# Flamingo block: gated convolutional cross-attention followed by a quantised gated feed-forward

A Trainium2 kernel in raw Bass, and a series of changes to it. Each change is traced through the code, then its result is given.

The kernel walks 32 heads in 8 groups of 4, and while one group goes through attention, the feed-forward of the group before it runs in the same slots. The sync engine loads context rows, input rows, Toeplitz taps and per-head factors into small rings and stores finished rows. PE transposes, convolves and multiplies by the weights, with ACT, DVE and Pool producing scaled rows, pair products, row statistics and per-row scalars. Many buffers have two or four slots chosen by head, group or feed-forward unit. Counting semaphores, one per kind of event or per slot and mostly compared against counts derived from the head or group number, order the accesses between the engines.

## The inputs

The reference program's inputs, by name, type and shape:

~~~text
x: float32 [16, 256, 512]
ctx_2048: float32 [16, 256, 512]
g_xattn: float32 [1]
g_ffn: float32 [1]
L0_xattn_ssm_kernel: float32 [32, 512]
L0_xattn_D: float32 [32]
L0_ffn_gate_up_packed: int32 [2816, 64]
L0_ffn_gate_up_scales: float16 [4, 2816]
L0_ffn_down_packed: int32 [512, 176]
L0_ffn_down_scales: float16 [11, 512]
~~~

## The kernel

This version passes the check below. Parts that the changes do not touch are left out, as marked.

~~~python
from contextlib import ExitStack
import concourse.bass as bass
from concourse import mybir
F32 = mybir.dt.float32
F16 = mybir.dt.float16
I32 = mybir.dt.int32
ALU = mybir.AluOpType
ACT = mybir.ActivationFunctionType
AX_X = mybir.AxisListType.X
RMAX = bass.bass_isa.ReduceOp.max
P = 128
BATCH, CHANNELS, L = 16, 256, 512
HD = 8
HEADS = CHANNELS // HD
LB = L // P
QUAD = 4
GROUPS = HEADS // QUAD
ROWS = QUAD * P
INNER = 1408
IC = INNER // P
GU = 2 * IC
HALF = HD * 8
EXT = HALF + 32
PAIRS = 4 * HALF + 32
ZW = 96
WORDS = 16
LN_EPS = 1e-5
RMS_EPS = 1e-6
UNITS = 2 * IC + 3 * QUAD
DOWN_PARTS = (range(0, 4), range(4, 8), range(8, IC))
SLOTS = [[] for _ in range(UNITS + 2)]
# ... lines 32 to 44 left out
BATCHES = [(0, 0, 6), (0, 6, 6), (0, 12, 6), (0, 18, 4), (1, 0, 2), (1, 2, 2)]
PIECES = []
# ... lines 47 to 50 left out
class Group:
    def __init__(self, number, halved, parity):
        self.n, self.halved, self.parity = number, halved, parity
    def next(self):
        return Group(self.n + 1, self.halved + self.parity, 1 - self.parity)
    def prev(self):
        return Group(self.n - 1, self.halved - 1 + self.parity, 1 - self.parity)
    def head(self, q):
        return self.n * QUAD + q
    def uses(self, q, ring):
        return self.n * (QUAD // ring) + q // ring
def static_group(n):
    return Group(n, n // 2, n % 2)
def wait(eng, sem, count):
    if not isinstance(count, int) or count > 0:
        eng.wait_ge(sem, count)
def flamingo_block(nc, x, ctx, g_xattn, g_ffn, taps, skip, gu_packed, gu_scales, dn_packed, dn_scales,
                   identity, out):
    with ExitStack() as es:
        def sb(name, shape, dt):
            return es.enter_context(nc.sbuf_tensor(name, shape, dt))
        def ps(name, shape, dt=F32):
            return es.enter_context(nc.psum_tensor(name, shape, dt))
        def sem(name):
            return es.enter_context(nc.semaphore(name))
        toeplitz = nc.dram_tensor("toeplitz_taps", [HEADS, 2, P + L], F16, kind="Internal").ap()
        tap_scale = nc.dram_tensor("tap_scale", [HEADS, 1], F32, kind="Internal").ap()
# ... lines 78 to 93 left out
        z2 = sb("z2", [P, 2, 2, HALF], F32)
        z_wrap = sb("z_wrap", [P, 2, 24], F32)
        o_cols = sb("o_cols", [P, 2, LB, P], F32)
        bn = sb("bn", [P, 2, 6], F32)
        head_small = sb("head_small", [P, 4, 17], F32)
        tap_factor = sb("tap_factor", [P, 2, QUAD], F32)
        x1 = sb("x1", [P, 2, QUAD, L], F32)
        xn_rows = sb("xn_rows", [P, L], F32)
        xn_cols = sb("xn_cols", [P, 2, 2, LB, ROWS], F16)
        silu_g = sb("silu_g", [P, 2, ROWS], F32)
        h32 = sb("h32", [P, 2, ROWS], F32)
        h = sb("h", [P, 2, IC, ROWS], F16)
        square = sb("square", [P, 2, L], F32)
        tile_small = sb("tile_small", [P, 2, 4], F32)
        const = sb("const", [P, 24], F32)
        k_small = sb("k_small", [HEADS, 8], F32)
        scale_gu = sb("scale_gu", [P, GU * LB], F16)
        scale_dn = sb("scale_dn", [P, LB * IC], F16)
        kp = silu_g[0:HEADS].rearrange("p a s -> p (a s)")[:, 0:P + L]
        kp_split = h32[0:HEADS].rearrange("p a s -> p (a s)")[:, 0:P + L].bitcast(F16).rearrange(
            "p (a s) -> p a s", a=2)
        x1_words = x1[:, :, :, :].rearrange("p a q l -> p (a q l)").bitcast(I32)
        n_gu, n_dn = GU * LB * WORDS, LB * IC * WORDS
        packed_gu, packed_dn = x1_words[:, 0:n_gu], x1_words[:, n_gu:n_gu + n_dn]
        diag = x1_words[:, n_gu + n_dn:n_gu + n_dn + 4 * 4 * P // 2].bitcast(F16).rearrange(
            "p (w j o) -> p w j o", w=4, j=4)
        VW = 6 * LB * WORDS
# ... lines 121 to 126 left out
        (MINUS_HALF, TANH_X, TANH_F, MAX_W, MAX_D, PEAK_W, PEAK_D, POW_W, POW_D, REC_W, REC_D, NORM_W, NORM_D,
         GATE_S, H_S, INV, INV2, EPS3) = range(18)
        def col(n):
            return const[:, n:n + 1]
        pair_bank = [[ps("gate0", [P, ROWS]), ps("up0", [P, ROWS])], [ps("gate1", [P, ROWS]), ps("up1", [P, ROWS])]]
# ... lines 132 to 165 left out
        y_done, squared, mean_square, y_rs, y_scale, out_ready = (
            sem("y_done"), sem("squared"), sem("mean_square"), sem("y_rs"), sem("y_scale"), sem("out_ready"))
        def small(q, c, n=1):
            return head_small[:, q % 4, c:c + n]
        def program(group_program, lead):
            lead()
            group_program(static_group(0), True, False, False)
            return group_program
        PAIRED = (GROUPS - 2) // 2
        def run_groups(eng, group_program):
            group_program(static_group(0), True, False, False)
            with eng.Fori(0, PAIRED) as turn:
                group_program(Group(turn * 2 + 1, turn, 1), True, True, False)
                group_program(Group(turn * 2 + 2, turn + 1, 0), True, True, False)
            group_program(static_group(GROUPS - 1), True, True, True)
            group_program(static_group(GROUPS), False, True, True)
        block = es.enter_context(nc.Block())
        @block.sync
        def _(sp):
            def rows_of(tensor, grp, q, half):
                if isinstance(grp.n, int):
                    channels = slice(grp.head(q) * HD, grp.head(q) * HD + HD)
                else:
                    channels = bass.ds(grp.n * (QUAD * HD) + q * HD, HD)
                return tensor[8 * half:8 * half + 8, channels, :].rearrange("b i l -> i b l")
            def load_c(grp, q):
                wait(sp, c_rows_ready, grp.head(q) - 1)
                for half in range(2):
                    sp.dma_start(c_in[64 * half:64 * half + 64, q % 2, :],
                                 rows_of(ctx, grp, q, half)).then_inc(c_loaded[q % 2], 16)
            def load_x(grp, q):
                wait(sp, x1_ready, grp.head(q) - 3)
                for half in range(2):
                    sp.dma_start(x_in[64 * half:64 * half + 64, q % 4, :],
                                 rows_of(x, grp, q, half)).then_inc(x_loaded[q % 4], 16)
            def load_taps(grp, q):
                wait(sp, conv_done, grp.head(q) * LB - LB)
                if isinstance(grp.n, int):
                    first = toeplitz[grp.head(q):grp.head(q) + 1, 0, 1:1 + L]
                else:
                    first = toeplitz[bass.ds(grp.n * QUAD + q, 1), 0, 1:1 + L]
                windows = bass.AP(tensor=first.tensor, offset=first.offset, ap=[[1, P], [P + L, 2], [1, L]])
                sp.dma_start(t_in[:, q % 2, :, :], windows).then_inc(t_loaded[q % 2], 16)
            def load_factor(grp):
                if isinstance(grp.n, int):
                    first = tap_scale[grp.head(0):grp.head(0) + QUAD, 0:1]
                else:
                    first = tap_scale[bass.ds(grp.n * QUAD, QUAD), 0:1]
                everywhere = bass.AP(tensor=first.tensor, offset=first.offset, ap=[[0, P], [1, QUAD]])
                sp.dma_start(tap_factor[:, grp.parity, :], everywhere).then_inc(factor_loaded[grp.parity], 16)
            def store(grp, q):
                sp.wait_ge(out_ready, grp.head(q) + 2)
                for half in range(2):
                    sp.dma_start(rows_of(out, grp, q, half),
                                 x1[64 * half:64 * half + 64, grp.parity, q, :]).then_inc(stored[grp.parity], 16)
            def one_group(grp, attention, feed, last):
                for t in range(UNITS + 2):
                    for stage, q, *_n in SLOTS[t] if attention else []:
                        if stage == "load_ct":
                            if not (last and q + 1 >= QUAD):
                                load_taps(grp, q + 1)
                            if not (last and q + 3 >= QUAD):
                                load_c(grp, q + 3)
                        elif stage == "load_x" and not (last and q + 3 >= QUAD):
                            load_x(grp, q + 3)
                            if q == 0 and not last:
                                load_factor(grp.next())
                    if feed and t >= 27 and (t - 27) % 3 == 0:
                        store(grp.prev(), (t - 27) // 3)
                if feed:
                    store(grp.prev(), QUAD - 1)
            for n in range(2):
                sp.sem_inc(stored[n], 16)
            sp.wait_ge(zeroed, 1)
            sp.dma_start(kp[:, P:], taps).then_inc(k_loaded, 16)
            sp.dma_start(k_small[:, 0:1], skip).then_inc(k_loaded, 16)
            first = static_group(0)
            load_c(first, 0)
            load_x(first, 0)
            sp.dma_start(ident[:, :], identity).then_inc(small_in, 16)
            sp.dma_start(const[:, TANH_X:TANH_X + 1], g_xattn.partition_broadcast(P)).then_inc(small_in, 16)
            sp.dma_start(const[:, TANH_F:TANH_F + 1], g_ffn.partition_broadcast(P)).then_inc(small_in, 16)
            sp.dma_start(scale_gu[:, :], gu_scales).then_inc(scales_in, 16)
            sp.dma_start(scale_dn[:, :], dn_scales).then_inc(scales_in, 16)
            sp.dma_start(packed_gu[:, :], gu_packed).then_inc(w_loaded, 16)
            sp.dma_start(packed_dn[:, :], dn_packed).then_inc(w_loaded, 16)
            load_c(first, 1)
            load_x(first, 1)
            load_x(first, 2)
            sp.wait_ge(k_step, 7)
            sp.dma_start(toeplitz, kp_split[:, :, :]).then_inc(taps_stored, 16)
            sp.dma_start(tap_scale, k_small[:, 3:4]).then_inc(taps_stored, 16)
            sp.wait_ge(taps_stored, 32)
            load_factor(first)
            load_taps(first, 0)
            load_c(first, 2)
            run_groups(sp, one_group)
            for n in range(2):
                sp.wait_ge(stored[n], 2 * 16 * QUAD * (GROUPS // 2) + 16)
        @block.tensor
        def _(pe):
            def turn(bank, src, done):
                for b in range(LB):
                    mm = pe.transpose(bank[:, P * b:P * b + P], src[:, b], ident[:, :])
                mm.then_inc(done, 1)
            def turned_out_before(grp, q):
                return grp.head(q) - (1 if q == 1 else 2)
            def turned_in_before(grp, q, last):
                ahead = 3 if q < QUAD - 1 else 2
                return grp.head(min(q + ahead, QUAD) if last else q + ahead)
            def turn_c(grp, q):
                wait(pe, c_cols_ready, grp.head(q) * 2)
                wait(pe, x1_ready, turned_out_before(grp, q))
                pe.wait_ge(c_rows_ready, grp.head(q) + 1)
                turn(turn_a, c_scaled[:, :].rearrange("p (b t) -> p b t", b=LB), c_turned)
            def turn_q(grp, q):
                wait(pe, q_cols_ready, grp.head(q) * 2)
                wait(pe, xn_lo, turned_out_before(grp, q))
                pe.wait_ge(q_rows_ready, grp.head(q) + 1)
                turn(turn_b, q_rows[:, :].rearrange("p (b t) -> p b t", b=LB), q_turned)
            def turn_out(grp, q, last):
                pe.wait_ge(c_cols_ready, turned_in_before(grp, q, last) * 2)
                wait(pe, x1_ready, grp.head(q))
                pe.wait_ge(o_ready, (grp.head(q) + 1) * LB)
                turn(turn_a, o_cols[:, q % 2], out_turned)
            def turn_x(grp, q, last):
                pe.wait_ge(q_cols_ready, turned_in_before(grp, q, last) * 2)
                wait(pe, xn_lo, grp.head(q))
                pe.wait_ge(xn_rows_ready, grp.head(q) + 1)
                turn(turn_b, xn_rows[:, :].rearrange("p (b t) -> p b t", b=LB), xn_turned)
# ... lines 296 to 310 left out
            def products(bank, steps):
                for k, (sta, mov) in enumerate(steps):
                    pe.matmul(bank, sta(0), mov(0), start=(k == 0), stop=False)
                    pe.matmul(bank, sta(0), mov(1), start=False, stop=False)
                    mm = pe.matmul(bank, sta(1), mov(0), start=False, stop=(k == len(steps) - 1))
                return mm
# ... lines 317 to 349 left out
            def one_group(grp, attention, feed, last):
                for t in range(UNITS):
                    for stage, q, *n in SLOTS[t] if attention else []:
                        if stage == "conv":
                            conv(grp, q, n[0])
                        elif stage == "turn_c" and not (last and q >= QUAD):
                            turn_c(grp, q)
                        elif stage == "turn_q" and not (last and q >= QUAD):
                            turn_q(grp, q)
                        elif stage == "turn_out":
                            turn_out(grp, q, last)
                        elif stage == "turn_x":
                            turn_x(grp, q, last)
                    if feed and t < 2 * IC:
                        gate_or_up(grp.prev(), t // 2, t % 2)
                    elif feed:
                        down(grp.prev(), (t - 2 * IC) // 3, (t - 2 * IC) % 3)
# ... lines 367 to 383 left out
        def _(act):
            def scale_c(grp, q):
                wait(act, c_turned, grp.head(q))
                act.wait_ge(c_recip, grp.head(q) + 1)
                act.activation(c_scaled[:, :].rearrange("p (b t) -> p b t", b=LB)[:, :, ::-1],
                               c_in[:, q % 2, :].rearrange("p (b t) -> p b t", b=LB),
                               ACT.Copy, scale=small(q, CREC)).then_inc(c_rows_ready, 1)
            def make_q(grp, q):
                wait(act, q_turned, grp.head(q))
                act.wait_ge(q_affine, grp.head(q) + 1)
                act.activation(q_rows[:, :], x_in[:, q % 4, :], ACT.Identity, scale=small(q, QS),
                               bias=small(q, QB)).then_inc(q_rows_ready, 1)
            def extend(dst, bank, done, scale):
                src = bank[:, :].rearrange("p (g c) -> p g c", c=HALF)
                act.activation(dst[:, :, 0:HALF], src, ACT.Copy, scale=scale).then_inc(done, 1)
                act.activation(dst[:, :, HALF:EXT], src[:, :, 0:EXT - HALF], ACT.Copy, scale=scale).then_inc(done, 1)
            def take_c(grp, q):
                wait(act, pairs_ready, grp.head(q) * 4)
                act.wait_ge(c_turned, grp.head(q) + 1)
                extend(c_cols, turn_a, c_cols_ready, 32.0)
            def take_q(grp, q):
                wait(act, z_filled, (grp.head(q) - 1) * LB * 3)
                act.wait_ge(q_turned, grp.head(q) + 1)
                extend(q_cols[:, q % 2], turn_b, q_cols_ready, 1.0)
            def pairs_high(grp, q, n):
                if n == 0:
                    wait(act, conv_done, (grp.head(q) - 1) * LB)
                act.wait_ge(pairs_ready, grp.head(q) * 4 + 2 * n + 2)
                act.activation(pair_hi[:, q % 2, 4 * n:4 * n + 4, :], pair32[:, 4 * n:4 * n + 4, :],
                               ACT.Copy).then_inc(pairs_hi, 1)
            def normalise(grp, q):
                wait(act, xn_turned, grp.head(q))
                act.wait_ge(xn_affine, grp.head(q) + 1)
                act.activation(xn_rows[:, :].rearrange("p (b k m) -> p b m k", b=LB, k=4),
                               x1[:, grp.parity, q, :].rearrange("p (b m k) -> p b m k", b=LB, k=4),
                               ACT.Identity, scale=small(q, RS2),
                               bias=small(q, QB2)).then_inc(xn_rows_ready, 1)
            def x_high(grp, q):
                act.wait_ge(xn_turned, grp.head(q) + 1)
                act.activation(xn_cols[:, grp.parity, 0, :, q * P:q * P + P],
                               turn_b[:, :].rearrange("p (b r) -> p b r", b=LB), ACT.Copy).then_inc(xn_hi, 1)
            def silu(grp, u):
                f = grp.n * IC
                if u >= 2:
                    act.wait_ge(h_ready, f + u - 1)
                act.wait_ge(gate_done, f + u + 1)
                act.activation(silu_g[:, u % 2, :], pair_bank[u % 2][0][:, :], ACT.Silu,
                               scale=col(GATE_S)).then_inc(silu_done, 1)
            def h_high(grp, u):
                f = grp.n * IC
                act.wait_ge(h_ready, f + u + 1)
                act.activation(h[:, 0, u, :], h32[:, u % 2, :], ACT.Copy).then_inc(h_hi, 1)
            def square_y(grp, s):
                if s >= 2:
                    act.wait_ge(mean_square, grp.head(s) - 1)
                act.wait_ge(y_done, grp.head(s) + 1)
                act.activation(square[:, s % 2, :], y_bank[s % 2][:, :], ACT.Square,
                               scale=L ** -0.5, accum_out=tile_small[:, s % 2, 0:1]).then_inc(squared, 2)
            def one_group(grp, attention, feed, last):
                for t in range(UNITS + 2):
                    if feed:
                        if t % 2 == 1 and t < 2 * IC:
                            silu(grp.prev(), t // 2)
                        if t % 2 == 0 and 2 <= t <= 2 * IC:
                            h_high(grp.prev(), t // 2 - 1)
                        if t >= 25 and (t - 25) % 3 == 0:
                            square_y(grp.prev(), (t - 25) // 3)
                    for stage, q, *n in SLOTS[t] if attention else []:
                        if last and q >= QUAD:
                            continue
                        if stage == "turn_c":
                            take_c(grp, q)
                        elif stage == "turn_q":
                            take_q(grp, q)
                        elif stage == "pairs":
                            pairs_high(grp, q, n[0])
                        elif stage == "turn_out":
                            normalise(grp, q)
                        elif stage == "turn_x":
                            x_high(grp, q)
                        elif stage == "stats":
                            scale_c(grp, q)
                            make_q(grp, q)
            act.wait_ge(small_in, 48)
            act.activation(col(TANH_X), col(TANH_X), ACT.Tanh).then_inc(tanh_done, 1)
            act.activation(col(TANH_F), col(TANH_F), ACT.Tanh).then_inc(tanh_done, 1)
            first = static_group(0)
            scale_c(first, 0)
            make_q(first, 0)
            act.wait_ge(w_small, 10)
            for w, (batch, is_down, tile, c0, nc_) in enumerate(PIECES):
                act.wait_ge(w_turned, w + 1)
                dst = w_dn[:, 0, c0:c0 + nc_, tile * P:tile * P + P] if is_down else w_gu[:, 0, :, tile * P:tile * P + P]
                act.activation(dst, w_bank[w % 4][:, 0:nc_ * P].rearrange("p (c o) -> p c o", o=P), ACT.Copy,
                               scale=col(NORM_D if is_down else NORM_W)).then_inc(w_hi, 1)
            take_c(first, 0)
            take_q(first, 0)
            pairs_high(first, 0, 0)
            pairs_high(first, 0, 1)
            scale_c(first, 1)
            make_q(first, 1)
            run_groups(act, one_group)
        @block.gpsimd
        def _(pool):
            def row_scalars(grp, q):
                n = grp.head(q)
                pool.wait_ge(var_ready, 2 * n + 2)
                pool.tensor_tensor(small(q, RS), small(q, VE), col(MINUS_HALF), ALU.pow).then_inc(rs_ready, 1)
                if q % 4 == 0:
                    home = grp if q == 0 else grp.next()
                    pool.wait_ge(factor_loaded[home.parity], (home.halved + 1) * 16)
                pool.wait_ge(c_recip, n + 1)
                parity = grp.parity if q < QUAD else 1 - grp.parity
                pool.tensor_tensor(small(q, RF), small(q, CPOW), tap_factor[:, parity, q % 4:q % 4 + 1],
                                   ALU.mult).then_inc(row_factor, 1)
                pool.wait_ge(rs_ready, n + 1)
                pool.tensor_tensor(small(q, QS), small(q, RS), small(q, CPOW), ALU.mult).then_inc(q_scale, 1)
                pool.wait_ge(q_scale, n + 1)
                pool.tensor_tensor(small(q, QB), small(q, NEG), small(q, QS), ALU.mult).then_inc(q_affine, 1)
            def norm_scalars(grp, q):
                n = grp.head(q)
                pool.wait_ge(var2_ready, 2 * n + 2)
                pool.tensor_tensor(small(q, RS2), small(q, VE2), col(MINUS_HALF), ALU.pow).then_inc(rs2_ready, 1)
                pool.wait_ge(rs2_ready, n + 1)
                pool.tensor_tensor(small(q, QB2), small(q, NEG2), small(q, RS2), ALU.mult).then_inc(xn_affine, 1)
            def y_scalars(grp, s):
                n = grp.head(s)
                pool.wait_ge(squared, 2 * n + 2)
                pool.tensor_tensor(tile_small[:, s % 2, 1:2], tile_small[:, s % 2, 0:1], col(EPS3),
                                   ALU.add).then_inc(mean_square, 1)
                pool.wait_ge(mean_square, n + 1)
                pool.tensor_tensor(tile_small[:, s % 2, 2:3], tile_small[:, s % 2, 1:2], col(MINUS_HALF),
                                   ALU.pow).then_inc(y_rs, 1)
                if s >= 2:
                    pool.wait_ge(out_ready, n)
                pool.wait_ge(y_rs, n + 1)
                pool.tensor_tensor(tile_small[:, s % 2, 3:4], tile_small[:, s % 2, 2:3], col(TANH_F),
                                   ALU.mult).then_inc(y_scale, 1)
            def one_group(grp, attention, feed, last):
                for t in range(UNITS + 2):
                    if feed and t >= 25 and (t - 25) % 3 == 0:
                        y_scalars(grp.prev(), (t - 25) // 3)
                    for stage, q, *_n in SLOTS[t] if attention else []:
                        if last and q >= QUAD:
                            continue
                        if stage == "stats":
                            row_scalars(grp, q)
                        elif stage == "turn_out":
                            norm_scalars(grp, q)
            pool.wait_ge(w_small, 2)
            pool.partition_all_reduce(col(PEAK_W), col(MAX_W), P, RMAX).then_inc(w_peak, 1)
            pool.partition_all_reduce(col(PEAK_D), col(MAX_D), P, RMAX).then_inc(w_peak, 1)
            first = static_group(0)
            row_scalars(first, 0)
            pool.wait_ge(ident_cast, 2)
            for w, (batch, is_down, tile, c0, nc_) in enumerate(PIECES):
                if w >= 4:
                    pool.wait_ge(w_turned, w - 3)
                for j in range(nc_):
                    scales, c = (scale_dn, tile * IC + c0 + j) if is_down else (scale_gu, tile * LB + j)
# ... lines 544 to 549 left out
        def _(dve):
            def stats(grp, q):
                n = grp.head(q)
                dve.wait_ge(c_loaded[q % 2], (grp.uses(q, 2) + 1) * 32)
                dve.tensor_reduce(small(q, PEAK), c_in[:, q % 2, :], AX_X, ALU.max,
                                  apply_absolute_value=True).then_inc(c_peak, 1)
                dve.wait_ge(x_loaded[q % 4], (grp.uses(q, 4) + 1) * 32)
                dve.bn_stats(bn[:, 0, :], x_in[:, q % 4, :]).then_inc(x_moments, 1)
                dve.wait_ge(x_moments, n + 1)
                dve.wait_ge(c_peak, n + 1)
                dve.tensor_scalar(small(q, PEAK), small(q, PEAK), 2.0 ** -60, None, ALU.max).then_inc(c_clamped, 1)
                dve.bn_aggr(small(q, MEAN, 2), bn[:, 0, :]).then_inc(x_aggr, 1)
                dve.wait_ge(c_clamped, n + 1)
                dve.tensor_scalar(small(q, CPOW).bitcast(I32), small(q, PEAK).bitcast(I32), 0x7F800000, None,
                                  ALU.bitwise_and).then_inc(c_pow, 1)
                dve.wait_ge(x_aggr, n + 1)
                dve.tensor_scalar(small(q, NEG), small(q, MEAN), -1.0, None, ALU.mult).then_inc(var_ready, 1)
                dve.tensor_scalar(small(q, VE), small(q, VAR), LN_EPS, 1024.0, ALU.add, ALU.mult).then_inc(var_ready, 1)
                dve.wait_ge(c_pow, n + 1)
                dve.reciprocal(small(q, CREC), small(q, CPOW)).then_inc(c_recip, 1)
            def pairs(grp, q, n):
                if n == 0:
                    wait(dve, pairs_hi, grp.head(q) * 2)
                    wait(dve, pairs_lo, grp.head(q) * 2)
                    dve.wait_ge(c_cols_ready, grp.head(q) * 2 + 2)
                g = slice(4 * n, 4 * n + 4)
                first = c_cols[:, g, 0:HALF]
                dve.tensor_tensor(pair32[:, g, 0:4 * HALF].rearrange("p g (d c) -> p g d c", d=4),
                                  spread(first, 0, 4), spread(first, 8, 4), ALU.mult).then_inc(pairs_ready, 1)
                dve.tensor_tensor(pair32[:, g, 4 * HALF:PAIRS], c_cols[:, g, 0:32], c_cols[:, g, 32:64],
                                  ALU.mult).then_inc(pairs_ready, 1)
            def pairs_low(grp, q, n):
                dve.wait_ge(pairs_hi, grp.head(q) * 2 + n + 1)
                g = slice(4 * n, 4 * n + 4)
                dve.tensor_tensor(pair_lo[:, q % 2, g, :], pair32[:, g, :], pair_hi[:, q % 2, g, :],
                                  ALU.subtract).then_inc(pairs_lo, 1)
            def spread(ap, step, count):
                a = [list(pair) for pair in ap.ap]
                return bass.AP(tensor=ap.tensor, offset=ap.offset, ap=[a[0], a[1], [step, count], a[2]])
            def weigh(grp, q, n):
                m = grp.head(q) * LB + n
                if n == 0:
                    dve.wait_ge(q_cols_ready, grp.head(q) * 2 + 2)
                    wait(dve, out_turned, grp.head(q) - 1)
                wait(dve, z1_done, m)
                wait(dve, wrap_done, m)
                dve.wait_ge(conv_done, m + 1)
                y = conv_bank[:, :, 0:HALF]
                ql = q_cols[:, q % 2, 2 * n:2 * n + 2, 0:HALF]
                dve.tensor_tensor(spread(z[:, :, 0, 0:HALF], ZW + 8, 4), spread(y, HALF, 4), spread(ql, 0, 4),
                                  ALU.mult).then_inc(z_filled, 1)
                dve.tensor_tensor(z[:, :, 4:7, 0:HALF], spread(conv_bank[:, :, HALF:2 * HALF], HALF, 3),
                                  spread(q_cols[:, q % 2, 2 * n:2 * n + 2, 8:8 + HALF], 8, 3),
                                  ALU.mult).then_inc(z_filled, 1)
                dve.tensor_tensor(z[:, :, 7, 0:HALF].rearrange("p g (k c) -> p g k c", k=2),
                                  spread(conv_bank[:, :, 4 * HALF:PAIRS], 0, 2),
                                  spread(q_cols[:, q % 2, 2 * n:2 * n + 2, 32:64], 32, 2),
                                  ALU.mult).then_inc(z_filled, 1)
                dve.wait_ge(z_filled, 3 * m + 3)
                wait(dve, z2_done, m)
                dve.tensor_tensor(z1[:, :, :, :], z[:, :, 0:4, 0:HALF], z[:, :, 4:8, 0:HALF],
                                  ALU.add).then_inc(z1_done, 1)
                wait(dve, o_ready, m)
                dve.tensor_reduce(z_wrap[:, :, :], z[:, :, 1:4, HALF:HALF + 24].rearrange("p g d c -> p g c d"), AX_X,
                                  ALU.add).then_inc(wrap_done, 1)
# ... lines 615 to 622 left out
            def add_attention(grp, q):
                n = grp.head(q)
                if q == 0:
                    dve.wait_ge(stored[grp.parity], grp.halved * (2 * 16 * QUAD) + 16)
                dve.wait_ge(row_factor, n + 1)
                dve.wait_ge(out_turned, n + 1)
                dve.scalar_tensor_tensor(x1[:, grp.parity, q, :], turn_a[:, :], small(q, RF), x_in[:, q % 4, :],
                                         ALU.mult, ALU.add).then_inc(x1_ready, 1)
                dve.wait_ge(x1_ready, n + 1)
                dve.bn_stats(bn[:, 1, :], x1[:, grp.parity, q, :]).then_inc(x1_moments, 1)
                dve.wait_ge(x1_moments, n + 1)
                dve.tensor_copy(small(q, VE2), small(q, VE2))
                dve.bn_aggr(small(q, MEAN2, 2), bn[:, 1, :]).then_inc(x1_aggr, 1)
                dve.wait_ge(x1_aggr, n + 1)
                dve.tensor_scalar(small(q, NEG2), small(q, MEAN2), -1.0, None, ALU.mult).then_inc(var2_ready, 1)
                dve.tensor_scalar(small(q, VE2), small(q, VAR2), LN_EPS, 2.0 ** -16, ALU.add,
                                  ALU.mult).then_inc(var2_ready, 1)
            def x_low(grp, q):
                dve.wait_ge(xn_hi, grp.head(q) + 1)
                dve.tensor_tensor(xn_cols[:, grp.parity, 1, :, q * P:q * P + P],
                                  turn_b[:, :].rearrange("p (b r) -> p b r", b=LB),
                                  xn_cols[:, grp.parity, 0, :, q * P:q * P + P], ALU.subtract).then_inc(xn_lo, 1)
            def make_h(grp, u):
                f = grp.n * IC
                if u >= 2:
                    dve.wait_ge(h_hi, f + u - 1)
                dve.wait_ge(up_done, f + u + 1)
                dve.wait_ge(silu_done, f + u + 1)
                dve.scalar_tensor_tensor(h32[:, u % 2, :], pair_bank[u % 2][1][:, :], col(H_S), silu_g[:, u % 2, :],
                                         ALU.mult, ALU.mult).then_inc(h_ready, 1)
            def h_low(grp, u):
                dve.wait_ge(h_hi, grp.n * IC + u + 1)
                dve.tensor_tensor(h[:, 1, u, :], h32[:, u % 2, :], h[:, 0, u, :], ALU.subtract).then_inc(h_lo, 1)
            def finish(grp, s):
                dve.wait_ge(y_scale, grp.head(s) + 1)
                rows = x1[:, grp.parity, s, :]
                dve.scalar_tensor_tensor(rows, y_bank[s % 2][:, :], tile_small[:, s % 2, 3:4], rows, ALU.mult,
                                         ALU.add).then_inc(out_ready, 1)
            def one_group(grp, attention, feed, last):
                for t in range(UNITS + 2):
                    if feed:
                        if t % 2 == 0 and 2 <= t <= 2 * IC:
                            make_h(grp.prev(), t // 2 - 1)
                        if t % 2 == 1 and 3 <= t <= 2 * IC + 1:
                            h_low(grp.prev(), (t - 3) // 2)
                        if t >= 26 and (t - 26) % 3 == 0:
                            finish(grp.prev(), (t - 26) // 3)
                    for stage, q, *n in SLOTS[t] if attention else []:
                        if stage == "conv":
                            weigh(grp, q, n[0])
                            if n[0] == 2 and not (last and q + 1 >= QUAD):
                                pairs_low(grp, q + 1, 0)
                                pairs_low(grp, q + 1, 1)
                        elif last and q >= QUAD:
                            continue
                        elif stage == "pairs":
                            pairs(grp, q, n[0])
                        elif stage == "turn_out":
                            add_attention(grp, q)
                        elif stage == "turn_x":
                            x_low(grp, q)
                        elif stage == "stats":
                            stats(grp, q)
            dve.memset(kp[:, 0:P], 0.0).then_inc(zeroed, 1)
            dve.memset(const[:, MINUS_HALF:MINUS_HALF + 1], -0.5).then_inc(zeroed, 1)
            dve.memset(z[:, :, :, :], 0.0).then_inc(zeroed, 1)
            dve.memset(head_small[:, :, :], 0.0).then_inc(zeroed, 1)
            dve.wait_ge(zeroed, 4)
            dve.wait_ge(k_loaded, 32)
            dve.tensor_tensor(kp[:, P:P + 1], kp[:, P:P + 1], k_small[:, 0:1], ALU.add).then_inc(k_step, 1)
            dve.wait_ge(k_step, 1)
            dve.tensor_reduce(k_small[:, 1:2], kp[:, P:], AX_X, ALU.max, apply_absolute_value=True).then_inc(k_step, 1)
            dve.wait_ge(k_step, 2)
            dve.tensor_scalar(k_small[:, 2:3], k_small[:, 1:2], 2.0 ** -60, None, ALU.max).then_inc(k_step, 1)
            dve.wait_ge(k_step, 3)
            dve.tensor_scalar(k_small[:, 4:5].bitcast(I32), k_small[:, 2:3].bitcast(I32), 0x7F800000, None,
                              ALU.bitwise_and).then_inc(k_step, 1)
            dve.wait_ge(k_step, 4)
            dve.reciprocal(k_small[:, 5:6], k_small[:, 4:5]).then_inc(k_step, 1)
            dve.wait_ge(tanh_done, 2)
            dve.tensor_scalar(k_small[:, 3:4], k_small[:, 4:5], const[0:HEADS, TANH_X:TANH_X + 1], 2.0 ** -10, ALU.mult,
                              ALU.mult).then_inc(k_step, 1)
            dve.wait_ge(k_step, 6)
            dve.tensor_scalar(kp[:, :], kp[:, :], k_small[:, 5:6], 32.0, ALU.mult, ALU.mult).then_inc(bits_done, 1)
            dve.wait_ge(bits_done, 1)
            dve.tensor_copy(kp_split[:, 0, :], kp[:, :]).then_inc(bits_done, 1)
            dve.wait_ge(bits_done, 2)
            dve.tensor_tensor(kp_split[:, 1, :], kp[:, :], kp_split[:, 0, :], ALU.subtract).then_inc(k_step, 1)
            dve.wait_ge(scales_in, 32)
            dve.tensor_reduce(col(MAX_W), scale_gu[:, :], AX_X, ALU.max, apply_absolute_value=True).then_inc(w_small, 1)
            dve.tensor_reduce(col(MAX_D), scale_dn[:, :], AX_X, ALU.max, apply_absolute_value=True).then_inc(w_small, 1)
            first = static_group(0)
            stats(first, 0)
            dve.wait_ge(small_in, 48)
# ... lines 717 to 720 left out
            peaks, powers, recips = (const[:, c:c + 2] for c in (PEAK_W, POW_W, REC_W))
            dve.tensor_scalar(peaks, peaks, 2.0 ** -24, None, ALU.max).then_inc(w_small, 1)
            dve.wait_ge(w_small, 3)
            dve.tensor_scalar(powers.bitcast(I32), peaks.bitcast(I32), 0x7F800000, None,
                              ALU.bitwise_and).then_inc(w_small, 1)
            dve.wait_ge(w_small, 4)
            dve.reciprocal(recips, powers).then_inc(w_small, 1)
            dve.tensor_scalar(col(GATE_S), col(POW_W), 2.0 ** -8, None, ALU.mult).then_inc(w_small, 1)
            dve.wait_ge(w_small, 6)
            dve.tensor_scalar(const[:, NORM_W:NORM_W + 2], recips, 2.0 ** 14, None, ALU.mult).then_inc(w_small, 1)
            dve.tensor_scalar(col(H_S), col(REC_W), 2.0 ** -18, None, ALU.mult).then_inc(w_small, 1)
            dve.tensor_scalar(col(INV), col(REC_W), col(REC_W), col(REC_D), ALU.mult, ALU.mult).then_inc(w_small, 1)
            dve.wait_ge(w_small, 9)
            dve.tensor_scalar(col(INV2), col(INV), 2.0 ** -10, None, ALU.mult).then_inc(w_small, 1)
            dve.wait_ge(w_small, 10)
            dve.tensor_scalar(col(EPS3), col(INV2), col(INV2), RMS_EPS, ALU.mult, ALU.mult).then_inc(w_small, 1)
            dve.wait_ge(w_small, 11)
            bits = [2]
            def unpack(batch):
# ... lines 740 to 782 left out
def kernel(x, ctx_2048, g_xattn, g_ffn, L0_xattn_ssm_kernel, L0_xattn_D, L0_ffn_gate_up_packed, L0_ffn_gate_up_scales,
# ... lines 784 to 787 left out
    def packed_tiles(words):
        words = np.asarray(words)
        return np.ascontiguousarray(words.reshape(-1, P, words.shape[1]).transpose(1, 0, 2).reshape(P, -1))
    def scale_tiles(scales):
        scales = np.asarray(scales)
        return np.ascontiguousarray(scales.reshape(scales.shape[0], -1, P).transpose(2, 1, 0).reshape(P, -1))
# ... lines 794 to 807 left out
    aps = [nc.dram_tensor(n, a.shape, mybir.dt.from_np(a.dtype), kind="ExternalInput").ap() for n, a in arrays.items()]
    out = nc.dram_tensor("out", (BATCH, CHANNELS, L), F32, kind="ExternalOutput").ap()
# ... lines 810 to 813 left out
~~~

## The check

Each version is built for the chip and then run in the instruction-level simulator with its race detector on. The run must end, and the outputs must be finite and agree with the reference within bounds. A version can fail by a data race (a PSUM bank conflict among them), a semaphore race, a deadlock, NaN or inf, wrong values, a read of memory that it has not written, or a refusal by the build. The simulator fills memory that was never written with NaN and refuses most reads of bytes that still belong to an earlier tile.

## Change 1, to the kernel above

~~~diff
--- before.py
+++ after.py
@@ -103,7 +103,7 @@
         silu_g = sb("silu_g", [P, 2, ROWS], F32)
         h32 = sb("h32", [P, 2, ROWS], F32)
         h = sb("h", [P, 2, IC, ROWS], F16)
-        square = sb("square", [P, 2, L], F32)
+        square = sb("square", [P, L], F32)
         tile_small = sb("tile_small", [P, 2, 4], F32)
         const = sb("const", [P, 24], F32)
         k_small = sb("k_small", [HEADS, 8], F32)
@@ -437,7 +437,7 @@
                 if s >= 2:
                     act.wait_ge(mean_square, grp.head(s) - 1)
                 act.wait_ge(y_done, grp.head(s) + 1)
-                act.activation(square[:, s % 2, :], y_bank[s % 2][:, :], ACT.Square,
+                act.activation(square[:, :], y_bank[s % 2][:, :], ACT.Square,
                                scale=L ** -0.5, accum_out=tile_small[:, s % 2, 0:1]).then_inc(squared, 2)
             def one_group(grp, attention, feed, last):
                 for t in range(UNITS + 2):
~~~

The change makes `square` a single [P, L] buffer, so every `square_y` activation writes the same bytes instead of alternating between two halves. Two things are to be checked: whether successive `square_y` writes to `square` may share bytes with no wait between them, and whether each `tile_small[:, s % 2, 0:1]` is still held until `y_scalars` has read it.

`square_y` runs on ACT for s = 0 to 3, at t = 25, 28, 31 and 34. Its guard is `act.wait_ge(mean_square, grp.head(s) - 1)`, under `if s >= 2`. `y_scalars` raises `mean_square` to n + 1 after `squared` reached 2n + 2, so the guard covers the activation of s - 2, not s - 1. For s = 1 it is skipped, and the wait left is `y_done`, for the input in `y_bank[1]`. For s = 3 the guard reaches only the activation of s = 1, so the s = 3 activation writes the bytes of s = 2 unordered. The Trainium skill's ScalarE page states that back-to-back ACTIVATEs overlap, so issue order does not settle it. No printed line reads `square`, and the value carried on, `accum_out`, still goes to two separate halves, so the race lies in the write to `square` alone.

`tile_small[:, s % 2, 0:1]` keeps two halves. For s = 2 and 3 the guard shows that `y_scalars` has read the half. For s = 0 and 1, `h_high` has awaited `h_ready` from a `make_h` that DVE issues behind the previous rows' `finish`, which awaits `y_scale`. This place holds; `square` is a data race.

Verdict: it fails with a data race.

Result: the version failed with a data race.

~~~text
RaceCondition: Single-core race (core 0)
WRITE(square) without proper synchronization with prior op WRITE(square) which is Activation instruction #150, but this WRITE is only synchronized with Activation instructions through #149.
Prior Instruction I-4731 : ACT Activation out=[dt.float32@square_set:[[512, 128], [1, 512]], dt.float32@tile_small_set:[[8, 128], [1, 1]]] in=[dt.float32@gate1_set:[[512, 128], [1, 512]], 0, 0.04419417382415922, 0] func=ActivationFunctionType.Square  update:S[squared]+=2
Current Instruction I-4738 : ACT Activation out=[dt.float32@square_set:[[512, 128], [1, 512]], dt.float32@tile_small_set+4:[[8, 128], [1, 1]]] in=[dt.float32@up1_set:[[512, 128], [1, 512]], 0, 0.04419417382415922, 0] func=ActivationFunctionType.Square  update:S[squared]+=2
~~~

## Change 2, to the kernel above

~~~diff
--- before.py
+++ after.py
@@ -199,6 +199,7 @@
                     sp.dma_start(x_in[64 * half:64 * half + 64, q % 4, :],
                                  rows_of(x, grp, q, half)).then_inc(x_loaded[q % 4], 16)
             def load_taps(grp, q):
+                sp.wait_ge(zeroed, 1)
                 wait(sp, conv_done, grp.head(q) * LB - LB)
                 if isinstance(grp.n, int):
                     first = toeplitz[grp.head(q):grp.head(q) + 1, 0, 1:1 + L]
@@ -207,6 +208,8 @@
                 windows = bass.AP(tensor=first.tensor, offset=first.offset, ap=[[1, P], [P + L, 2], [1, L]])
                 sp.dma_start(t_in[:, q % 2, :, :], windows).then_inc(t_loaded[q % 2], 16)
             def load_factor(grp):
+                sp.wait_ge(zeroed, 1)
+                wait(sp, row_factor, grp.head(0) - QUAD)
                 if isinstance(grp.n, int):
                     first = tap_scale[grp.head(0):grp.head(0) + QUAD, 0:1]
                 else:
@@ -214,6 +217,7 @@
                 everywhere = bass.AP(tensor=first.tensor, offset=first.offset, ap=[[0, P], [1, QUAD]])
                 sp.dma_start(tap_factor[:, grp.parity, :], everywhere).then_inc(factor_loaded[grp.parity], 16)
             def store(grp, q):
+                sp.wait_ge(zeroed, 1)
                 sp.wait_ge(out_ready, grp.head(q) + 2)
                 for half in range(2):
                     sp.dma_start(rows_of(out, grp, q, half),
~~~

The change adds a `zeroed` wait to `load_taps`, `load_factor` and `store`, and a `row_factor` wait to `load_factor`. Two things are to be checked: whether `row_factor` can reach `grp.head(0) - QUAD` without any transfer queued behind `load_factor` on the sync engine, and whether `zeroed` has reached 1 wherever the three functions wait for it.

The loads made before the groups and in group 0 ask for `row_factor` at -4 and 0, and `wait` emits nothing for either. In group n the call `load_factor(grp.next())` asks for 4(n + 1) - 4 = 4n. Directly ahead of it stands `load_x(grp, q + 3)` with q = 0, whose `wait(sp, x1_ready, grp.head(q) - 3)` asks for 4n + 3 - 3 = 4n. `add_attention` raises `x1_ready` once per head, after `dve.wait_ge(row_factor, n + 1)`. So `x1_ready` at 4n already means `row_factor` at 4n, and the new wait needs no transfer queued behind it.

`zeroed` is raised by four DVE memsets; the first clears `kp[:, 0:P]` and waits for nothing from the sync engine. The sync program itself has `sp.wait_ge(zeroed, 1)` ahead of its first transfer, and so ahead of every `load_taps`, `load_factor` and `store`. The count only climbs from 1 to 4, so the added waits pass at once. The waits on `conv_done` and `out_ready` still stand before their transfers, so no order is lost.

Verdict: it passes the check.

Result: the version passed the check.

## Change 3, to the kernel above

~~~diff
--- before.py
+++ after.py
@@ -492,24 +492,30 @@
                 if q % 4 == 0:
                     home = grp if q == 0 else grp.next()
                     pool.wait_ge(factor_loaded[home.parity], (home.halved + 1) * 16)
+                pool.wait_ge(tanh_done, 2)
                 pool.wait_ge(c_recip, n + 1)
                 parity = grp.parity if q < QUAD else 1 - grp.parity
-                pool.tensor_tensor(small(q, RF), small(q, CPOW), tap_factor[:, parity, q % 4:q % 4 + 1],
-                                   ALU.mult).then_inc(row_factor, 1)
+                pool.tensor_scalar(small(q, RF), small(q, CPOW), tap_factor[:, parity, q % 4:q % 4 + 1],
+                                   col(TANH_X), ALU.mult, ALU.mult).then_inc(row_factor, 1)
                 pool.wait_ge(rs_ready, n + 1)
                 pool.tensor_tensor(small(q, QS), small(q, RS), small(q, CPOW), ALU.mult).then_inc(q_scale, 1)
+                pool.wait_ge(tanh_done, 2)
                 pool.wait_ge(q_scale, n + 1)
-                pool.tensor_tensor(small(q, QB), small(q, NEG), small(q, QS), ALU.mult).then_inc(q_affine, 1)
+                pool.tensor_scalar(small(q, QB), small(q, MEAN), small(q, QS), -1.0, ALU.mult,
+                                   ALU.mult).then_inc(q_affine, 1)
             def norm_scalars(grp, q):
                 n = grp.head(q)
-                pool.wait_ge(var2_ready, 2 * n + 2)
+                pool.wait_ge(var2_ready, n + 1)
                 pool.tensor_tensor(small(q, RS2), small(q, VE2), col(MINUS_HALF), ALU.pow).then_inc(rs2_ready, 1)
+                pool.wait_ge(tanh_done, 2)
                 pool.wait_ge(rs2_ready, n + 1)
-                pool.tensor_tensor(small(q, QB2), small(q, NEG2), small(q, RS2), ALU.mult).then_inc(xn_affine, 1)
+                pool.tensor_scalar(small(q, QB2), small(q, MEAN2), small(q, RS2), -1.0, ALU.mult,
+                                   ALU.mult).then_inc(xn_affine, 1)
             def y_scalars(grp, s):
                 n = grp.head(s)
+                pool.wait_ge(w_small, 11)
                 pool.wait_ge(squared, 2 * n + 2)
-                pool.tensor_tensor(tile_small[:, s % 2, 1:2], tile_small[:, s % 2, 0:1], col(EPS3),
+                pool.tensor_scalar(tile_small[:, s % 2, 1:2], tile_small[:, s % 2, 0:1], 1.0 / L, col(EPS3), ALU.mult,
                                    ALU.add).then_inc(mean_square, 1)
                 pool.wait_ge(mean_square, n + 1)
                 pool.tensor_tensor(tile_small[:, s % 2, 2:3], tile_small[:, s % 2, 1:2], col(MINUS_HALF),
@@ -563,7 +569,6 @@
                 dve.tensor_scalar(small(q, CPOW).bitcast(I32), small(q, PEAK).bitcast(I32), 0x7F800000, None,
                                   ALU.bitwise_and).then_inc(c_pow, 1)
                 dve.wait_ge(x_aggr, n + 1)
-                dve.tensor_scalar(small(q, NEG), small(q, MEAN), -1.0, None, ALU.mult).then_inc(var_ready, 1)
                 dve.tensor_scalar(small(q, VE), small(q, VAR), LN_EPS, 1024.0, ALU.add, ALU.mult).then_inc(var_ready, 1)
                 dve.wait_ge(c_pow, n + 1)
                 dve.reciprocal(small(q, CREC), small(q, CPOW)).then_inc(c_recip, 1)
~~~

The change rewrites several GPSIMD products as `tensor_scalar` with extra factors, adds waits, lowers the `var2_ready` wait in `norm_scalars`, and drops the vector engine's `NEG` instruction. Two things are to be checked: whether `var_ready` reaches the `2 * n + 2` that `row_scalars` awaits for every head, and whether `var2_ready` at `n + 1` implies that this head's `VE2` has been written.

`stats` now raises `var_ready` once per head, on the `VE` instruction. `row_scalars` keeps `pool.wait_ge(var_ready, 2 * n + 2)`: head 0 asks for 2 where `stats(first, 0)` supplies 1. Pool can leave head n only after the stats of head 2n + 1, and 32 heads give 32 counts while head 16 asks for 34.

Whether Pool already stops at head 0 depends on where DVE runs the stats of head 1, which the printed lines do not show; for head 2 the circle closes on printed lines. Pool awaits 6, the stats of head 5. These need `load_c` of head 5, which awaits `c_rows_ready` at 4, the fourth `scale_c`. On ACT every `scale_c` is followed by its `make_q`, so three of those stand before the fourth `scale_c`. The third awaits `q_affine` at 3, which Pool raises only at the end of `row_scalars` for head 2.

`add_attention` gives `var2_ready` two counts per head, `NEG2` first. `n + 1` is met by `NEG2` alone for head 0 and by earlier heads afterwards, so `VE2` would be read unordered. `row_scalars(first, 0)` precedes every `norm_scalars` on Pool, so the missing count is met first: a deadlock.

Verdict: it deadlocks.

Result: the version deadlocked.

~~~text
DeadlockException: Deadlock detected!
simulate(): machine quiescent with 27 timeline(s) still parked — deadlock:
  core 0 I-4310: parked on SemWait { wait: SyncWait { sync_type: semaphore, id: 138, ant_name: Some("q_affine"), wait_mode: sem_ge_imm, wait_value: Some(1), wait_reg: None }, receive_overhead_ns: 8 }
  core 0 I-4312: parked on DeviceAcquire { device: Engine { engine: Activation, component: WAIT_STAGE }, role: OTHER, parts: DeviceParts { mask: 65535, mode: 0 } }
  core 0 I-5177: parked on SemWait { wait: SyncWait { sync_type: semaphore, id: 134, ant_name: Some("var_ready"), wait_mode: sem_ge_imm, wait_value: Some(2), wait_reg: None }, receive_overhead_ns: 35 }
  core 0 I-5180: parked on DeviceAcquire { device: Engine { engine: Pool, component: WAIT_STAGE }, role: OTHER, parts: DeviceParts { mask: 65535, mode: 0 } }
[cut]
~~~

## Change 4, on top of change 2

~~~diff
--- before.py
+++ after.py
@@ -195,12 +195,13 @@
                                  rows_of(ctx, grp, q, half)).then_inc(c_loaded[q % 2], 16)
             def load_x(grp, q):
                 wait(sp, x1_ready, grp.head(q) - 3)
+                sp.wait_ge(zeroed, 1)
                 for half in range(2):
                     sp.dma_start(x_in[64 * half:64 * half + 64, q % 4, :],
                                  rows_of(x, grp, q, half)).then_inc(x_loaded[q % 4], 16)
             def load_taps(grp, q):
+                wait(sp, conv_done, grp.head(q) * LB - LB)
                 sp.wait_ge(zeroed, 1)
-                wait(sp, conv_done, grp.head(q) * LB - LB)
                 if isinstance(grp.n, int):
                     first = toeplitz[grp.head(q):grp.head(q) + 1, 0, 1:1 + L]
                 else:
@@ -208,8 +209,6 @@
                 windows = bass.AP(tensor=first.tensor, offset=first.offset, ap=[[1, P], [P + L, 2], [1, L]])
                 sp.dma_start(t_in[:, q % 2, :, :], windows).then_inc(t_loaded[q % 2], 16)
             def load_factor(grp):
-                sp.wait_ge(zeroed, 1)
-                wait(sp, row_factor, grp.head(0) - QUAD)
                 if isinstance(grp.n, int):
                     first = tap_scale[grp.head(0):grp.head(0) + QUAD, 0:1]
                 else:
@@ -217,7 +216,6 @@
                 everywhere = bass.AP(tensor=first.tensor, offset=first.offset, ap=[[0, P], [1, QUAD]])
                 sp.dma_start(tap_factor[:, grp.parity, :], everywhere).then_inc(factor_loaded[grp.parity], 16)
             def store(grp, q):
-                sp.wait_ge(zeroed, 1)
                 sp.wait_ge(out_ready, grp.head(q) + 2)
                 for half in range(2):
                     sp.dma_start(rows_of(out, grp, q, half),
~~~

The change adds a `zeroed` wait to `load_x`, swaps the two waits in `load_taps`, and removes the `zeroed` and `row_factor` waits from `load_factor` and the `zeroed` wait from `store`. Two things are to be checked: whether `load_factor` overwrites a `tap_factor` half only after `row_scalars` last read it, and whether `load_x`'s `zeroed` wait is satisfiable at every call.

`row_scalars` reads a `tap_factor` half in the very instruction that raises `row_factor`. In group n, `load_factor(grp.next())` fills the half last held by group n - 1, heads 4n - 4 to 4n - 1. It follows `load_x(grp, q + 3)` with q = 0, whose `x1_ready` wait asks for 4n + 3 - 3 = 4n. Each `add_attention` passes `dve.wait_ge(row_factor, n + 1)` before the instruction that raises `x1_ready`. So 4n there means that the reads through head 4n - 1 are complete. The half's earlier load has landed as well, because `row_scalars` awaited `factor_loaded` at `(home.halved + 1) * 16` before reading. Group 0 fills half 1, which has no earlier holder. The removed `row_factor` wait asked for nothing more.

`sp.wait_ge(zeroed, 1)` stands in the sync program ahead of `load_x(first, 0)`, and DVE's opening memset raises the count without waiting on any load. It then only climbs to 4, so each `load_x` passes. `load_taps` still has both waits before its transfer, and `store` keeps `out_ready`.

Verdict: it passes the check.

Result: the version passed the check.

## Change 5, on top of change 2

~~~diff
--- before.py
+++ after.py
@@ -190,17 +190,19 @@
                 return tensor[8 * half:8 * half + 8, channels, :].rearrange("b i l -> i b l")
             def load_c(grp, q):
                 wait(sp, c_rows_ready, grp.head(q) - 1)
+                sp.wait_ge(zeroed, 1)
                 for half in range(2):
                     sp.dma_start(c_in[64 * half:64 * half + 64, q % 2, :],
                                  rows_of(ctx, grp, q, half)).then_inc(c_loaded[q % 2], 16)
             def load_x(grp, q):
                 wait(sp, x1_ready, grp.head(q) - 3)
+                sp.wait_ge(zeroed, 1)
                 for half in range(2):
                     sp.dma_start(x_in[64 * half:64 * half + 64, q % 4, :],
                                  rows_of(x, grp, q, half)).then_inc(x_loaded[q % 4], 16)
             def load_taps(grp, q):
+                wait(sp, conv_done, grp.head(q) * LB - LB)
                 sp.wait_ge(zeroed, 1)
-                wait(sp, conv_done, grp.head(q) * LB - LB)
                 if isinstance(grp.n, int):
                     first = toeplitz[grp.head(q):grp.head(q) + 1, 0, 1:1 + L]
                 else:
@@ -208,8 +210,6 @@
                 windows = bass.AP(tensor=first.tensor, offset=first.offset, ap=[[1, P], [P + L, 2], [1, L]])
                 sp.dma_start(t_in[:, q % 2, :, :], windows).then_inc(t_loaded[q % 2], 16)
             def load_factor(grp):
-                sp.wait_ge(zeroed, 1)
-                wait(sp, row_factor, grp.head(0) - QUAD)
                 if isinstance(grp.n, int):
                     first = tap_scale[grp.head(0):grp.head(0) + QUAD, 0:1]
                 else:
@@ -217,7 +217,6 @@
                 everywhere = bass.AP(tensor=first.tensor, offset=first.offset, ap=[[0, P], [1, QUAD]])
                 sp.dma_start(tap_factor[:, grp.parity, :], everywhere).then_inc(factor_loaded[grp.parity], 16)
             def store(grp, q):
-                sp.wait_ge(zeroed, 1)
                 sp.wait_ge(out_ready, grp.head(q) + 2)
                 for half in range(2):
                     sp.dma_start(rows_of(out, grp, q, half),
~~~

The change adds `zeroed` waits to `load_c` and `load_x`, reorders those in `load_taps`, and removes `load_factor`'s `zeroed` and `row_factor` waits and `store`'s `zeroed` wait. Two things are to be checked: whether the first `load_c` and `load_x` calls can pass their `zeroed` waits, and whether other waits order `load_factor`'s write to `tap_factor` after `row_scalars`' last read of that half.

`load_c(first, 0)` and `load_x(first, 0)` ask for `c_rows_ready` at -1 and `x1_ready` at -3, for which `wait` emits nothing; their `zeroed` waits remain. Ahead of both the sync program has `sp.wait_ge(zeroed, 1)`. DVE opens with `dve.memset(kp[:, 0:P], 0.0).then_inc(zeroed, 1)`, which waits for no load. The count is 1 before the first call and climbs to 4, so these waits pass, as does the one in `load_taps`, which still precedes its transfer.

`load_factor` now carries no wait of its own. Take group 1: it fills half 0, last read for heads 0 to 3 of group 0. Just ahead, `load_x(grp, 3)` awaits `x1_ready` at 7 - 3 = 4. The fourth count comes from `add_attention` of head 3, behind `dve.wait_ge(row_factor, n + 1)`, here 4. That count is raised by the Pool instruction that reads the half, and `row_scalars` had awaited the half's own load through `factor_loaded`. For group n the numbers are 4n on both sides, so reads and the older write are finished before the new transfer issues.

Verdict: it passes the check.

Result: the version passed the check.

## Change 6, on top of change 2

~~~diff
--- before.py
+++ after.py
@@ -195,12 +195,13 @@
                                  rows_of(ctx, grp, q, half)).then_inc(c_loaded[q % 2], 16)
             def load_x(grp, q):
                 wait(sp, x1_ready, grp.head(q) - 3)
+                sp.wait_ge(zeroed, 1)
                 for half in range(2):
                     sp.dma_start(x_in[64 * half:64 * half + 64, q % 4, :],
                                  rows_of(x, grp, q, half)).then_inc(x_loaded[q % 4], 16)
             def load_taps(grp, q):
+                wait(sp, conv_done, grp.head(q) * LB - LB)
                 sp.wait_ge(zeroed, 1)
-                wait(sp, conv_done, grp.head(q) * LB - LB)
                 if isinstance(grp.n, int):
                     first = toeplitz[grp.head(q):grp.head(q) + 1, 0, 1:1 + L]
                 else:
@@ -208,8 +209,8 @@
                 windows = bass.AP(tensor=first.tensor, offset=first.offset, ap=[[1, P], [P + L, 2], [1, L]])
                 sp.dma_start(t_in[:, q % 2, :, :], windows).then_inc(t_loaded[q % 2], 16)
             def load_factor(grp):
+                wait(sp, row_factor, grp.head(0) - QUAD)
                 sp.wait_ge(zeroed, 1)
-                wait(sp, row_factor, grp.head(0) - QUAD)
                 if isinstance(grp.n, int):
                     first = tap_scale[grp.head(0):grp.head(0) + QUAD, 0:1]
                 else:
@@ -217,8 +218,8 @@
                 everywhere = bass.AP(tensor=first.tensor, offset=first.offset, ap=[[0, P], [1, QUAD]])
                 sp.dma_start(tap_factor[:, grp.parity, :], everywhere).then_inc(factor_loaded[grp.parity], 16)
             def store(grp, q):
+                sp.wait_ge(out_ready, grp.head(q) + 2)
                 sp.wait_ge(zeroed, 1)
-                sp.wait_ge(out_ready, grp.head(q) + 2)
                 for half in range(2):
                     sp.dma_start(rows_of(out, grp, q, half),
                                  x1[64 * half:64 * half + 64, grp.parity, q, :]).then_inc(stored[grp.parity], 16)
@@ -638,7 +639,6 @@
                 dve.tensor_copy(small(q, VE2), small(q, VE2))
                 dve.bn_aggr(small(q, MEAN2, 2), bn[:, 1, :]).then_inc(x1_aggr, 1)
                 dve.wait_ge(x1_aggr, n + 1)
-                dve.tensor_scalar(small(q, NEG2), small(q, MEAN2), -1.0, None, ALU.mult).then_inc(var2_ready, 1)
                 dve.tensor_scalar(small(q, VE2), small(q, VAR2), LN_EPS, 2.0 ** -16, ALU.add,
                                   ALU.mult).then_inc(var2_ready, 1)
             def x_low(grp, q):
@@ -703,9 +703,7 @@
                               ALU.bitwise_and).then_inc(k_step, 1)
             dve.wait_ge(k_step, 4)
             dve.reciprocal(k_small[:, 5:6], k_small[:, 4:5]).then_inc(k_step, 1)
-            dve.wait_ge(tanh_done, 2)
-            dve.tensor_scalar(k_small[:, 3:4], k_small[:, 4:5], const[0:HEADS, TANH_X:TANH_X + 1], 2.0 ** -10, ALU.mult,
-                              ALU.mult).then_inc(k_step, 1)
+            dve.tensor_scalar(k_small[:, 3:4], k_small[:, 4:5], 2.0 ** -10, None, ALU.mult).then_inc(k_step, 1)
             dve.wait_ge(k_step, 6)
             dve.tensor_scalar(kp[:, :], kp[:, :], k_small[:, 5:6], 32.0, ALU.mult, ALU.mult).then_inc(bits_done, 1)
             dve.wait_ge(bits_done, 1)
~~~

The change moves `zeroed` waits on the sync engine, drops the `NEG2` instruction from `add_attention`, and computes `k_small[:, 3:4]` without `TANH_X` or its wait. Two things are to be checked: whether the factor `TANH_X` still enters the row factor `RF` exactly once, and whether `norm_scalars` still gets the `var2_ready` count and the `NEG2` value that it uses.

`RF` is `small(q, CPOW)` times `tap_factor`, loaded from `tap_scale`, which is stored from `k_small[:, 3:4]`. That column is now `k_small[:, 4:5]` times 2 ** -10, so `TANH_X` enters zero times and attention would be added ungated. `k_step` still reaches 6, so nothing stops there.

`add_attention` now raises `var2_ready` once per head, to 1 after head 0. `norm_scalars` for head 0 awaits 2 before raising `xn_affine`, and ACT's `normalise` for head 0 awaits `xn_affine` at 1. The second count must come from `add_attention` of head 1, which awaits `out_turned` at 2. `turn_out` for q = 1 awaits `c_cols_ready` at 4 * 2 = 8, so `take_c` of head 3. `turn_c` of head 3 awaits `x1_ready` at 1, which depends on `turn_out` of head 0, so `SLOTS` holds that stage first. ACT walks the same `SLOTS`: `take_c` of head 3 is behind the parked `normalise`.

The circle is closed. `NEG2` would also stay at its memset zero, but no output is reached to show either wrong value.

Verdict: it deadlocks.

Result: the version deadlocked.

~~~text
DeadlockException: Deadlock detected!
simulate(): machine quiescent with 18 timeline(s) still parked — deadlock:
  core 0 I-109: parked on SemWait { wait: SyncWait { sync_type: semaphore, id: 149, ant_name: Some("conv_done"), wait_mode: sem_ge_imm, wait_value: Some(8), wait_reg: None }, receive_overhead_ns: 0 }
  core 0 I-4476: parked on SemWait { wait: SyncWait { sync_type: semaphore, id: 162, ant_name: Some("xn_affine"), wait_mode: sem_ge_imm, wait_value: Some(1), wait_reg: None }, receive_overhead_ns: 8 }
  core 0 I-4478: parked on DeviceAcquire { device: Engine { engine: Activation, component: WAIT_STAGE }, role: OTHER, parts: DeviceParts { mask: 65535, mode: 0 } }
[cut]
~~~
